# A change to a kernel

A Trainium2 kernel in raw Bass. Each change is traced through the code before it is run; then its result is given, and at the end why.

## The inputs

From the reference program:

~~~python
kernel_name = 'mk_xattn_ffn_d2_seqx_r8_51dac0'
~~~

The reference program's inputs, by name, type and shape:

~~~text
x: float32 [128, 64, 128]
ctx_1024: float32 [128, 64, 128]
L0_xattn_Wq: float32 [128, 128]
L0_xattn_bq: float32 [128]
L0_xattn_Wk: float32 [128, 128]
L0_xattn_bk: float32 [128]
L0_xattn_Wv: float32 [128, 128]
L0_xattn_bv: float32 [128]
L0_xattn_Wo: float32 [128, 128]
L0_xattn_bo: float32 [128]
L0_xattn_Wg: float32 [128, 1]
L0_xattn_ln_q_g: float32 [128]
L0_xattn_ln_q_b: float32 [128]
L0_xattn_ln_kv_g: float32 [128]
L0_xattn_ln_kv_b: float32 [128]
L0_xattn_ln_o_g: float32 [128]
L0_xattn_ln_o_b: float32 [128]
L0_ffn_w1_w: float32 [512, 128]
L0_ffn_w1_s: float32 [512]
L0_ffn_w2_w: float32 [512, 128]
L0_ffn_w2_s: float32 [512]
L0_ffn_h1_w: float32 [512, 512]
L0_ffn_h1_s: float32 [512]
L0_ffn_h2_w: float32 [512, 512]
L0_ffn_h2_s: float32 [512]
L0_ffn_w3_w: float32 [128, 512]
L0_ffn_w3_s: float32 [128]
L1_xattn_w_q: float32 [128, 128]
L1_xattn_b_q: float32 [128]
L1_xattn_w_k: float32 [128, 128]
L1_xattn_b_k: float32 [128]
L1_xattn_w_v: float32 [128, 128]
L1_xattn_b_v: float32 [128]
L1_xattn_w_o: float32 [128, 128]
L1_xattn_b_o: float32 [128]
L1_ffn_W1: float32 [128, 512]
L1_ffn_b1: float32 [512]
L1_ffn_W2: float32 [512, 128]
L1_ffn_b2: float32 [128]
~~~

## The kernel

This version passes the check below. Parts that the changes do not touch are left out, as marked.

~~~python
from contextlib import ExitStack
import concourse.bass as bass
from concourse import mybir
ALU = mybir.AluOpType
ACT = mybir.ActivationFunctionType
AX = mybir.AxisListType
F32 = mybir.dt.float32
F32R = mybir.dt.float32r
BF16 = mybir.dt.bfloat16
I32 = mybir.dt.int32
P = 128
EPS = 1e-5
HEADS = 16
HEAD_DIM = 8
SEQ = 64
PER_TILE = P // SEQ
PAIRS = HEADS // 2
PAIR_COLS = 32
UNROLL = 4
UNIT_TILES = 2
UNIT = UNIT_TILES * P
GROUPS = 4
SETS = HEADS // GROUPS
PARTS = 3
def wait(eng, sem, count):
    if isinstance(count, int) and count <= 0:
        return
    eng.wait_ge(sem, count)
def span(i, width):
    return slice(i * width, (i + 1) * width) if isinstance(i, int) else bass.ds(i * width, width)
class Steps:
    def __init__(self, total, lead, lag, unroll):
        self.total, self.first, self.last, self.unroll = total, -lead, total + lag, unroll
# ... lines 34 to 43 left out
    def on(self, i):
        return not isinstance(i, int) or 0 <= i < self.total
CHUNK_TILES = 4
CHUNK = CHUNK_TILES * P
class Front:
    def __init__(self, nc, ctx, name, slots):
        def sb(part, shape, dt=F32):
            return ctx.enter_context(nc.sbuf_tensor(f"{name}_{part}", shape, dt))
        def sem(part):
            return ctx.enter_context(nc.semaphore(f"{name}_{part}"))
        self.slots = slots
        self.stats = sb("stats", [P, slots, CHUNK_TILES, 6])
        self.moments = sb("moments", [P, slots, CHUNK_TILES, 2])
        self.spread = sb("spread", [P, slots, CHUNK_TILES])
        self.rstd = sb("rstd", [P, slots, CHUNK_TILES])
        self.normed = sb("normed", [P, slots, CHUNK_TILES, P])
        self.x_hi, self.x_lo = sb("x_hi", [P, slots, CHUNK], F32R), sb("x_lo", [P, slots, CHUNK], F32R)
        self.stats_chain = sem("stats_chain")
        self.spread_ready = sem("spread_ready")
        self.rstd_ready = sem("rstd_ready")
        self.norm_ready = sem("norm_ready")
        self.in_t_done = sem("in_t_done")
# ... lines 66 to 74 stand in the diff
def front_moments(nc, t, front, dve, i, s):
    for k in range(CHUNK_TILES):
        last = nc.vector.bn_aggr(front.moments[:, s, k, :], front.stats[:, s, k, :])
    last.then_inc(front.stats_chain, 1)
def front_spread(nc, t, front, dve, i, s):
    dve.wait_ge(front.stats_chain, 2 * i + 2)
    wait(dve, front.rstd_ready, i + 1 - front.slots)
    nc.vector.tensor_scalar(front.spread[:, s, :], front.moments[:, s, :, 1], EPS, None, ALU.add).then_inc(front.spread_ready, 1)
def front_power(nc, t, front, pool, i, s):
    pool.wait_ge(front.spread_ready, i + 1)
# ... lines 85 to 95 stand in the diff
    pe.wait_ge(front.norm_ready, i + 1)
    wait(pe, front.x_lo_ready, i)
    for k in range(CHUNK_TILES):
        last = nc.tensor.transpose(bank[:, k * P:(k + 1) * P], front.normed[:, s, k, :], t.ident[:, :])
    last.then_inc(front.in_t_done, 1)
def front_take_in(nc, t, front, act, i, s, bank):
    act.wait_ge(front.in_t_done, i + 1)
    wait(act, front.up_done, 4 * (i + 1 - front.slots))
    nc.scalar.activation(front.x_hi[:, s, :], bank, ACT.Copy).then_inc(front.x_hi_ready, 1)
def front_split_in(nc, t, front, dve, i, s, bank):
    dve.wait_ge(front.x_hi_ready, i + 1)
    nc.vector.tensor_tensor(front.x_lo[:, s, :], bank, front.x_hi[:, s, :].bitcast(F32), ALU.subtract).then_inc(front.x_lo_ready, 1)
COLS = {name: n for n, name in enumerate(("bq", "bk", "bv", "ln_q_g", "ln_q_b", "ln_kv_g", "ln_kv_b", "b_q", "b_k", "b_v", "Wg"))}
FF_GROUPS, FF0_GROUPS = 13, 11
FF_FIRST = 3
FF_RAW_TILE = 12
# ... lines 112 to 119 stand in the diff
        def sem(part):
            return ctx.enter_context(nc.semaphore(f"open_{part}"))
        self.wide = scratch[:, 0:3, :]
        self.ps = ps
        self.piece_row = ctx.enter_context(nc.sbuf_tensor("piece_row", [P, PER_TILE], F32))
        self.sums = ctx.enter_context(nc.sbuf_tensor("open_sums", [P, 2], F32))
# ... lines 126 to 138 left out
    first, last = (t.load_steps + [t.tiles])[n:n + 2]
    eng.dma_start(t.x[:, first * P:last * P], t.x_in[:, first * P:last * P]).then_inc(t.tiles_loaded[n], 16)
def open_scalar(nc, t, a, op, act):
    act.dma_start(t.cols[:, :], a["cols"]).then_inc(op.cols_loaded, 16)
# ... lines 143 to 156 left out
def split_weights_hi(nc, t, op, act, j):
    for g in SPLIT_STEPS.get(j, ()):
        act.wait_ge(op.ff_loaded[0 if g < FF_FIRST else 1], 16)
        nc.scalar.activation(t.w_hi[:, g, :], raw_weights(t, g), ACT.Copy).then_inc(op.hi_taken, 1)
def split_weights_lo(nc, t, op, dve, j):
    for g in SPLIT_STEPS.get(j, ()):
        dve.wait_ge(op.hi_taken, g + 1)
        nc.vector.tensor_tensor(t.w_lo[:, g, :], raw_weights(t, g), t.w_hi[:, g, :].bitcast(F32), ALU.subtract).then_inc(op.lo_taken, 1)
def open_gpsimd(nc, t, op, pool):
    nc.gpsimd.memset(t.ident[:, :], 0.0).then_inc(op.zeros_ready, 1)
# ... lines 167 to 177 left out
        last = engine.memset(t.v_by_head[b * SEQ:(b + 1) * SEQ, slots, :, c0:c0 + 1], 1.0)
# ... lines 179 to 183 left out
def open_tensor(nc, t, op, pe):
# ... lines 185 to 190 left out
    nc.tensor.matmul(op.ps[:, 3:4], op.wide[:, 2, :], t.cols[:, c["Wg"]:c["Wg"] + 1], start=True, stop=True).then_inc(op.bias_done, 1)
# ... lines 192 to 200 left out
        last = nc.tensor.matmul(op.ps[:, span(n, P)], op.wide[:, n, :], t.wa[:, n, 3, :], start=True, stop=True)
# ... lines 202 to 208 left out
        last = nc.vector.tensor_reduce(out=t.later[:, n:n + 1], in_=row_of[:, :, n + 1:, :], op=ALU.add, axis=AX.XYZ)
# ... lines 210 to 215 left out
def open_weights(nc, t, op, dve):
# ... lines 217 to 224 left out
    nc.vector.tensor_scalar(t.gate_nb[:, :], op.ps[:, 3:4], -1.0, None, ALU.mult).then_inc(op.chain, 1)
# ... lines 226 to 237 left out
def open_rows(nc, t, op, dve):
# ... lines 239 to 242 left out
    for n in range(2):
        nc.vector.tensor_tensor(t.rows[:, n, :], t.rows[:, n, :], op.ps[:, span(n, P)], ALU.add)
def attention(nc, t, a, layer, front):
    gated = layer == 0
    T = t.tiles
    N = T // UNIT_TILES
    wq, wk, wv, wo = (t.wa[:, layer, n, :] for n in range(4))
    NORMS = 2 if gated else 1
# ... lines 251 to 256 stand in the diff
        return min(count, N)
    def landed(i, slots, copies):
        return 16 * copies * (i // slots + 1)
    with ExitStack() as ctx:
        def sb(name, shape, dt=F32):
            return ctx.enter_context(nc.sbuf_tensor(f"{name}{layer}", shape, dt))
        def psum(name, n=1):
            return ctx.enter_context(nc.psum_tensor(f"{name}{layer}", [P, 512 * n], F32))
        def sem(name):
            return ctx.enter_context(nc.semaphore(f"{name}{layer}"))
        stats = sb("stats", [P, UNROLL, NORMS, UNIT_TILES, 6])
        moments = sb("moments", [P, UNROLL, NORMS, UNIT_TILES, 2])
        spread = sb("spread", [P, UNROLL, NORMS, UNIT_TILES])
        rstd = sb("rstd", [P, UNROLL, NORMS, UNIT_TILES])
        normed = sb("normed", [P, 2, NORMS, UNIT_TILES, P])
        turned = sb("turned", [P, TURNED, NORMS, UNIT])
# ... lines 273 to 279 left out
        prob_t = sb("prob_t", [P, 2, GROUPS, UNIT_TILES, SETS, SEQ])
        av = sb("av", [P, GROUPS, P])
        rden = sb("rden", [P, HEADS, PER_TILE])
        heads_out = sb("heads_out", [P, PER_TILE, P])
        out_t = sb("out_t", [P, UNIT])
        ctx_in = sb("ctx_in", [P, CTX, UNIT_TILES, P])
        if gated:
# ... lines 287 to 289 left out
            y_stats = sb("y_stats", [P, 2, UNIT_TILES, 6])
            y_moments = sb("y_moments", [P, UNROLL, UNIT_TILES, 2])
# ... lines 292 to 301 stand in the diff
        moments_ready = sem("moments_ready")
        pool_chain = sem("pool_chain")
        rstd_ready = sem("rstd_ready")
        normed_ready = sem("normed_ready")
        in_t_done = sem("in_t_done")
# ... lines 307 to 318 left out
        exp_done = sem("exp_done")
# ... lines 320 to 329 left out
        if gated:
# ... lines 331 to 340 left out
            lo_largest = sem("lo_largest")
            lo_row_ready = sem("lo_row_ready")
# ... lines 343 to 347 left out
        with nc.Block() as block:
            @block.tensor
            def _(pe):
                def half_step(turned_unit, turned_half, unit, half):
                    i = turned_unit
                    if on(i):
                        wait(pe, shift_landed[i % 2], landed(i, 2, PER_TILE))
                        wait(pe, top_ready, 2 * min(i + 2, N - 1) + turned_half + 1)
                        wait(pe, exp_done, 2 * (i - 1) + turned_half + 1)
# ... lines 357 to 361 left out
                    if on(unit):
# ... lines 363 to 365 left out
                        wait(pe, exp_done, 2 * (unit - 3) + half + 1)
                    for k in range(UNIT_TILES):
                        for b in range(PER_TILE):
                            at = slice((PER_TILE * k + b) * SEQ, (PER_TILE * k + b + 1) * SEQ)
                            for g in range(GROUPS):
                                rows = slice(32 * g, 32 * (g + 1))
                                out = ps_w[b * SEQ:(b + 1) * SEQ, g * 512 + k * 256:g * 512 + (k + 1) * 256]
                                if g // 2 == half and on(unit):
                                    score = nc.tensor.matmul(out, qk_t[rows, unit % QKT, 0, at], qk_sets[rows, unit % UNROLL, :, 1, at],
                                                             start=True, stop=True)
                                if g // 2 == turned_half and on(i):
                                    shifted = nc.tensor.matmul(out, qk_t[rows, i % QKT, 1, at], qk_sets[rows, i % UNROLL, :, 0, at],
                                                               start=False, stop=k == UNIT_TILES - 1)
                    if on(i):
                        shifted.then_inc(shifted_done, 1)
# ... lines 381 to 388 stand in the diff
                        for n in range(NORMS):
                            for k in range(UNIT_TILES):
# ... lines 391 to 396 stand in the diff
                    half_step(j - 2, 0, j, 1)
                    lead(j, 0)
                    i = j - 3
                    if on(i):
                        wait(pe, exp_done, 2 * (i + 1))
# ... lines 402 to 404 left out
                        for k in range(UNIT_TILES):
                            for g in range(GROUPS):
# ... lines 407 to 420 left out
                    if on(i):
# ... lines 422 to 430 left out
                        nc.tensor.matmul(ps_mid[:, UNIT:2 * UNIT], wk, from_ctx, start=True, stop=True).then_inc(qk_done, 1)
# ... lines 432 to 438 left out
                    if on(i):
# ... lines 440 to 442 left out
                        nc.tensor.transpose(ps_turn[:, 0:P], top_parts[:, i % 2, :, :, :].rearrange("p g c m -> p (g c m)"),
                                            t.ident[:, :]).then_inc(top_turned, 1)
# ... lines 445 to 460 left out
                    if on(i):
# ... lines 462 to 464 left out
                        if gated:
                            for k in range(UNIT_TILES):
                                last = nc.tensor.matmul(ps_mid[:, UNIT + k:UNIT + k + 1], turned[:, i % TURNED, 0, k * P:(k + 1) * P],
                                                        t.gate_col[:, :], start=True, stop=True)
                            last.then_inc(gate_done, 1)
                        for k in range(UNIT_TILES):
                            last = nc.tensor.matmul(ps_mid[:, k * P:(k + 1) * P], from_ctx[:, k * P:(k + 1) * P], wv, start=True, stop=True)
# ... lines 472 to 474 left out
                    if j == N + 2:
                        wait(pe, exp_done, 2 * N)
                        front_turn_in(nc, t, front, pe, 0, 0, ps_w[:, 0:CHUNK])
                if gated:
# ... lines 479 to 490 stand in the diff
                    wait(act, shifted_done, 2 * i + half + 1)
                    wait(act, pv_done, i - 1)
                    nc.scalar.activation(prob_t[:, i % 2, 2 * half:2 * half + 2, :, :, :].rearrange("p g k m q -> p (g k m q)"),
# ... lines 494 to 505 stand in the diff
                        exps(j - 2, 0)
                    i = j - 3
# ... lines 508 to 512 left out
                    if on(i):
                        act.wait_ge(heads_t_done, i + 1)
                        wait(act, y_done, i)
                        nc.scalar.activation(out_t[:, :].rearrange("p (k b q) -> p b k q", k=UNIT_TILES, b=PER_TILE),
                                             ps_turn[:, 0:UNIT].rearrange("p (b k q) -> p b k q", k=UNIT_TILES, b=PER_TILE),
# ... lines 518 to 536 left out
                    if on(i):
                        act.wait_ge(top_turned, i + 1)
                        nc.scalar.activation(rounded[:, 0, :], ps_turn[:, 0:P], ACT.Copy, scale=-1.0).then_inc(top_split, 1)
# ... lines 540 to 573 left out
                    if gated and j in LO_STEPS:
                        if j == N - 4:
                            act.wait_ge(normed_ready, N)
# ... lines 577 to 581 left out
                    if j == N + 2:
                        front_take_in(nc, t, front, act, 0, 0, ps_w[:, 0:CHUNK])
# ... lines 584 to 587 left out
                for j in range(-5, N + 5):
                    step(j)
            @block.gpsimd
            def _(pool):
                def step(j):
# ... lines 593 to 602 stand in the diff
                                last = nc.gpsimd.tensor_scalar(normed[:, i % 2, n, k, :], src, moments[:, s, n, k, 0:1],
# ... lines 604 to 626 stand in the diff
                    if gated and on(i):
                        pool.wait_ge(y_spread_ready, i + 1)
# ... lines 629 to 638 left out
                        nc.gpsimd.tensor_tensor(t.x[:, span(i, UNIT)], y_gain[:, i % 2, :, :].rearrange("p k d -> p (k d)"),
                                                t.x[:, span(i, UNIT)], ALU.add).then_inc(x_done, 1)
                    if j == N:
# ... lines 642 to 649 left out
            def _(dve):
                def highest(i, half):
                    wait(dve, scores_done, 2 * i + half + 1)
                    wait(dve, top_turned, i - 1)
                    nc.vector.tensor_reduce(out=top[:, i % 2, half, :], in_=bank_pair(half).rearrange("p (a q) -> p a q", q=SEQ),
                                            op=ALU.max, axis=AX.X).then_inc(top_ready, 1)
                def step(j):
# ... lines 657 to 659 left out
                    if gated and on(i):
                        dve.wait_ge(y_chain, 2 * i + 1)
                        for k in range(UNIT_TILES):
# ... lines 663 to 675 stand in the diff
                                last = nc.vector.bn_stats(stats[:, s, n, k, :], src)
                        last.then_inc(stats_chain, 1)
                    i = j - 5
                    if gated and on(i):
# ... lines 680 to 682 left out
                        nc.vector.scalar_tensor_tensor(out=y_spread[:, i % 2, :], in0=gate_sq[:, span(i, UNIT_TILES)], scalar=EPS,
                                                       in1=y_moments[:, i % UNROLL, :, 1], op0=ALU.mult, op1=ALU.add).then_inc(y_spread_ready, 1)
                        wait(dve, x_done, i - 1)
                        for k in range(UNIT_TILES):
                            last = nc.vector.scalar_tensor_tensor(out=y_gain[:, i % 2, k, :], in0=y[:, i % UNROLL, k, :],
                                                                  scalar=y_moments[:, i % UNROLL, k, 0:1],
# ... lines 689 to 697 stand in the diff
                        last.then_inc(moments_ready, 1)
                    if on(j + 1):
                        highest(j + 1, 0)
                    i = j
                    if on(i):
                        dve.wait_ge(top_split, 5 * i + 2)
                        nc.vector.scalar_tensor_tensor(out=rest[:, :], in0=rounded[:, 0, :], scalar=t.later[:, 0:1],
                                                       in1=ps_turn[:, 0:P], op0=ALU.mult, op1=ALU.add).then_inc(top_split, 1)
# ... lines 706 to 711 left out
                    if on(i):
# ... lines 713 to 718 left out
                        else:
                            dve.wait_ge(biased, i + 1)
                            nc.vector.tensor_tensor(t.x[:, span(i, UNIT)], ps_y[:, 0:UNIT], t.x[:, span(i, UNIT)], ALU.add).then_inc(y_taken, 1)
# ... lines 722 to 736 left out
                    if gated and on(i):
                        dve.wait_ge(y_taken, i + 1)
                        wait(dve, y_chain, 2 * i)
                        for k in range(UNIT_TILES):
                            last = nc.vector.bn_stats(y_stats[:, i % 2, k, :], y[:, i % UNROLL, k, :])
                        last.then_inc(y_chain, 1)
                    if j == N:
                        wait(dve, x_done if gated else y_taken, 2)
                        front_measure(nc, t, front, dve, 0, 0)
                        front_moments(nc, t, front, dve, 0, 0)
                        front_spread(nc, t, front, dve, 0, 0)
                    if j == N + 1:
                        front_normalise(nc, t, front, dve, 0, 0)
# ... lines 750 to 764 stand in the diff
                                last = nc.vector.tensor_scalar(normed[:, i % 2, n, k, :], src, moments[:, i % UNROLL, n, k, 0:1],
                                                               rstd[:, i % UNROLL, n, k:k + 1], ALU.subtract, ALU.mult)
                        last.then_inc(normed_ready, 1)
                    if gated:
                        if j == 0:
                            dve.wait_ge(op.zeros_ready, op.LATE_ZEROS)
                            value_ones(nc.vector, t, slice(FIRST_SLOTS, UNROLL)).then_inc(op.chain, 1)
# ... lines 772 to 777 left out
                for j in range(-5, N + 5):
# ... lines 779 to 784 left out
            def _(sp):
                def load_ctx(i):
# ... lines 787 to 789 left out
                    if gated:
                        wait(sp, normed_ready, i + 1 - CTX)
                        sp.dma_start(ctx_in[:, s, :, :].rearrange("p k d -> p (k d)"), t.ctx_in[:, span(i, UNIT)]).then_inc(ctx_landed[s], 16)
                    else:
                        wait(sp, v_done, i + 1 - CTX)
                        wait(sp, qk_done, i + 1 - CTX)
                        sp.dma_start(ctx_in[:, s, :, :].rearrange("p k d -> p (k d)"),
                                     t.ctx_t[:, span(i, UNIT)]).then_inc(ctx_landed[s], 16)
# ... lines 798 to 820 left out
                for j in range(-8, N + 5):
                    step(j)
def split_products(nc, out, w_hi, w_lo, x_hi, x_lo, first, last):
    if w_lo is not None:
        nc.tensor.matmul(out, w_lo, x_hi, start=first, stop=False)
    nc.tensor.matmul(out, w_hi, x_lo, start=first and w_lo is None, stop=False)
    return nc.tensor.matmul(out, w_hi, x_hi, start=False, stop=last)
def gated_feed_forward(nc, t, front):
    N = t.tiles // CHUNK_TILES
    steps = Steps(N, lead=2, lag=2, unroll=1)
# ... lines 831 to 836 stand in the diff
            return ctx.enter_context(nc.sbuf_tensor(f"g_{name}", shape, dt))
        def psum(name, n=1):
            return ctx.enter_context(nc.psum_tensor(f"g_{name}", [P, 512 * n], F32))
        def sem(name):
            return ctx.enter_context(nc.semaphore(f"g_{name}"))
        h = sb("h", [P, 2, CHUNK])
        silu = sb("silu", [P, 2, CHUNK])
# ... lines 844 to 851 stand in the diff
        act_ready = [sem(f"act_ready{n}") for n in range(LEVELS)]
        hi_ready = [sem(f"hi_ready{n}") for n in range(LEVELS)]
        lo_ready = [sem(f"lo_ready{n}") for n in range(LEVELS)]
        out_done = sem("out_done")
        out_taken = sem("out_taken")
# ... lines 857 to 863 stand in the diff
            @block.tensor
            def _(pe):
                def program(with_lo):
                    def w(g, cols):
                        return t.w_hi[:, g, cols], t.w_lo[:, g, cols] if with_lo else None
                    def up(i, outputs):
                        if not on(i):
                            return
                        pe.wait_ge(front.x_lo_ready, i + 1)
                        for o in outputs:
                            wait(pe, *((act_ready[0], 4 * i), (act_ready[1], 4 * i - 2),
                                       (act_ready[1], 4 * i), (act_ready[0], 4 * i + 1))[o])
                            for g in range(2):
                                last = split_products(nc, bank(pair(o) + g), *w(g, slice(o * P, (o + 1) * P)),
# ... lines 878 to 898 left out
                    def down(i):
                        if not on(i):
                            return
                        final = isinstance(i, int) and i + 1 >= N
# ... lines 903 to 905 left out
                        for c in range(4):
                            if final:
                                wait(pe, lo_ready[LEVELS - 1], 4 * i + c + 1)
                            last = split_products(nc, ps_out[:, :], *w(10, slice(c * P, (c + 1) * P)),
                                                  h_hi[LEVELS - 1][:, c, :], h_lo[LEVELS - 1][:, c, :], c == 0, c == 3)
                        last.then_inc(out_done, 1)
                    def turn_back(i):
                        if on(i):
                            pe.wait_ge(out_taken, i + 1)
                            for k in range(CHUNK_TILES):
# ... lines 916 to 922 stand in the diff
                        down(j - 1)
                        up(j + 1, (2, 3))
# ... lines 925 to 934 stand in the diff
                    if not on(i):
                        return
                    for o in range(4):
                        wait(act, done[level], 4 * i + o + 1)
                        wait(act, lo_ready[level], 4 * i + o - 1)
                        if o < 2:
                            if level == 1:
                                wait(act, lo_ready[2], 4 * i)
                            elif isinstance(i, int) and i + 1 >= N:
# ... lines 944 to 976 left out
                def step(j, u):
                    if ahead(j + 1):
                        front_take_in(nc, t, front, act, j + 1, 0, ps_in[:, :])
                    hidden(j, 1)
                    silu_stage(j + 1, after=j - 1)
                    hidden(j, 2)
                steps.run(act, step)
# ... lines 984 to 990 stand in the diff
            def _(dve):
                def split_lo(i, level, o):
# ... lines 993 to 1006 left out
                def residual(i):
                    if on(i):
                        dve.wait_ge(back_done, i + 1)
                        nc.vector.tensor_tensor(t.x[:, span(i, CHUNK)], ps_out[:, :], t.x[:, span(i, CHUNK)], ALU.add).then_inc(x_done, 1)
                def step(j, u):
                    if ahead(j + 1):
# ... lines 1013 to 1021 stand in the diff
                        for o in range(1, 4):
                            split_lo(j, 1, o)
                    product_stage(j + 1)
# ... lines 1025 to 1030 stand in the diff
                steps.run(dve, step)
def plain_feed_forward(nc, t, front):
    N = t.tiles // CHUNK_TILES
    steps = Steps(N, lead=3, lag=3, unroll=2)
    on = steps.on
    def ahead(i):
        return on(i) and not (isinstance(i, int) and i == 0)
    with ExitStack() as ctx:
        def sb(name, shape, dt=F32):
            return ctx.enter_context(nc.sbuf_tensor(f"p_{name}", shape, dt))
        def psum(name, n=1):
            return ctx.enter_context(nc.psum_tensor(f"p_{name}", [P, 512 * n], F32))
        def sem(name):
            return ctx.enter_context(nc.semaphore(f"p_{name}"))
# ... lines 1045 to 1052 stand in the diff
        h_ready = sem("h_ready")
        hi_ready = sem("hi_ready")
        lo_ready = sem("lo_ready")
# ... lines 1056 to 1061 left out
            return of[:, n * 512:(n + 1) * 512]
        with nc.Block() as block:
# ... lines 1064 to 1070 stand in the diff
                            wait(pe, h_ready, 4 * (j - 1) + o + 1)
                            last = split_products(nc, bank(ps, o), t.w_hi[:, FF0_GROUPS, cols], t.w_lo[:, FF0_GROUPS, cols],
                                                  front.x_hi[:, u, :], front.x_lo[:, u, :], True, True)
                            last.then_inc(up_done, 1)
                    if ahead(j + 1):
                        front_turn_in(nc, t, front, pe, j + 1, 1 - u, ps_in)
                    i, s = j - 1, 1 - u
                    if on(i):
                        wait(pe, lo_ready, 4 * i + 4)
                        wait(pe, out_taken, i - 1)
                        for c in range(4):
                            cols = slice(c * P, (c + 1) * P)
                            last = split_products(nc, bank(ps_out, s), t.w_hi[:, FF0_GROUPS + 1, cols], t.w_lo[:, FF0_GROUPS + 1, cols],
# ... lines 1084 to 1094 left out
            def _(act):
                def step(j, u):
# ... lines 1097 to 1103 left out
                    for o in range(5):
                        if on(j) and o < 4:
                            wait(act, up_done, 4 * j + o + 1)
                            wait(act, lo_ready, 4 * j + o - 3)
                            nc.scalar.activation(h[:, o, :], bank(ps, o), ACT.Relu, bias=t.b1[:, o:o + 1]).then_inc(h_ready, 1)
# ... lines 1109 to 1121 left out
            def _(dve):
# ... lines 1123 to 1126 left out
                def step(j, u):
                    i, s = j - 3, 1 - u
                    if on(i):
                        dve.wait_ge(back_done, i + 1)
                        nc.vector.tensor_tensor(t.x[:, span(i, CHUNK)], ps_back[:, :], t.x[:, span(i, CHUNK)], ALU.add).then_inc(x_done, 1)
# ... lines 1132 to 1152 left out
            def _(sp):
# ... lines 1154 to 1156 left out
                sp.wait_ge(stored, 16 * N)
class Tensors:
    pass
def two_layer_xattn_ffn(nc, a, out):
    with ExitStack() as ctx:
        def sb(name, shape, dt=F32):
            return ctx.enter_context(nc.sbuf_tensor(name, shape, dt))
# ... lines 1164 to 1169 left out
        t.ctx_in = a["ctx"]
        t.ident = sb("ident", [P, P])
# ... lines 1172 to 1177 left out
        t.qk_sets = sb("qk_sets", [P, UNROLL, SETS, 2, UNIT])
        t.shift = sb("shift", [P, 2, GROUPS * P], BF16)
# ... lines 1180 to 1185 stand in the diff
        t.gate_nb = sb("gate_nb", [P, 1])
        t.w_hi = sb("w_hi", [P, FF_GROUPS, 512], F32R)
# ... lines 1188 to 1193 stand in the diff
        t.cols = sb("cols", [P, a["cols"].shape[1]])
        n = len(COLS)
        t.s = t.cols[:, n:n + 16].rearrange("p (n o) -> p n o", o=4)
        t.s3, t.b1, t.b2 = t.cols[:, n + 16:n + 17], t.cols[:, n + 17:n + 21], t.cols[:, n + 21:n + 22]
# ... lines 1198 to 1248 left out
~~~

## The check

Each version is built for the chip and then run in the instruction-level simulator with its race detector on. The run must end, and the outputs must be finite and agree with the reference within bounds. A version can fail by a data race, a semaphore race, a deadlock, NaN or inf, wrong values, a read of memory that it has not written, or a refusal by the build. The simulator fills memory that was never written with NaN and refuses most reads of bytes that still belong to an earlier tile.

## Change 1, to the kernel above

~~~diff
--- before.py
+++ after.py
@@ -66,9 +66,10 @@
         self.x_hi_ready = sem("x_hi_ready")
         self.x_lo_ready = sem("x_lo_ready")
         self.up_done = sem("up_done")
-def front_measure(nc, t, front, dve, i, s):
+def front_measure(nc, t, front, dve, i, s, chunk=None):
+    chunk = i if chunk is None else chunk
     for k in range(CHUNK_TILES):
-        last = nc.vector.bn_stats(front.stats[:, s, k, :], t.x[:, span(i * CHUNK_TILES + k, P)])
+        last = nc.vector.bn_stats(front.stats[:, s, k, :], t.x[:, span(chunk * CHUNK_TILES + k, P)])
     last.then_inc(front.stats_chain, 1)
     dve.wait_ge(front.stats_chain, 2 * i + 1)
     wait(dve, front.norm_ready, i + 1 - front.slots)
@@ -85,11 +86,12 @@
     wait(pool, front.norm_ready, i + 1 - front.slots)
     nc.gpsimd.tensor_tensor(front.rstd[:, s, :], front.spread[:, s, :], t.minus_half[:, 0:CHUNK_TILES],
                             ALU.pow).then_inc(front.rstd_ready, 1)
-def front_normalise(nc, t, front, dve, i, s):
+def front_normalise(nc, t, front, dve, i, s, chunk=None):
+    chunk = i if chunk is None else chunk
     dve.wait_ge(front.rstd_ready, i + 1)
     wait(dve, front.in_t_done, i + 1 - front.slots)
     for k in range(CHUNK_TILES):
-        last = nc.vector.tensor_scalar(front.normed[:, s, k, :], t.x[:, span(i * CHUNK_TILES + k, P)],
+        last = nc.vector.tensor_scalar(front.normed[:, s, k, :], t.x[:, span(chunk * CHUNK_TILES + k, P)],
                                        front.moments[:, s, k, 0:1], front.rstd[:, s, k:k + 1], ALU.subtract, ALU.mult)
     last.then_inc(front.norm_ready, 1)
 def front_turn_in(nc, t, front, pe, i, s, bank):
@@ -112,8 +114,8 @@
 SPLIT_STEPS = {-2: range(0, 7), **{j: range(j + 4, j + 5) for j in range(3, 9)}}
 LATE_GROUPS = 7
 EARLY_UNITS = 3
-FILL = ({(-3, 0): 5, (-1, 1): 6, (1, 0): 2, (1, 1): 6},
-        {(-3, 0): 12, (-2, 0): 2, (-1, 1): 8, (0, 0): 2, (1, 0): 2, (1, 1): 6})
+FILL = ({(-3, 0): 4, (-2, 0): 2, (-1, 0): 2, (-1, 1): 13, (0, 1): 8, (1, 0): 2, (1, 1): 6},
+        {(-3, 0): 4, (-2, 0): 2, (-1, 0): 2, (-1, 1): 8, (0, 0): 2, (1, 0): 2, (1, 1): 6})
 FIRST_SLOTS = 2
 class Opening:
     def __init__(self, nc, ctx, scratch, ps):
@@ -251,6 +253,7 @@
     SEQS = UNIT_TILES * PER_TILE
     LO_STEPS = {N - 4: (0,), N - 3: (1,), N - 2: (2,), N - 1: (3,), N: (4, 5), N + 1: (6, 7)}
     TURNED, CTX, QKT = 3, 5, 5
+    READY = 0 if gated else 2
     def on(i):
         return 0 <= i < N
     def upto(count):
@@ -292,10 +295,10 @@
             y_spread = sb("y_spread", [P, 2, UNIT_TILES])
             y_scale = sb("y_scale", [P, UNROLL, UNIT_TILES])
             y_gain = sb("y_gain", [P, 2, UNIT_TILES, P])
-        ps_w = psum("ps_w", GROUPS)
+        ps_w = t.ps_w
         ps_av = psum("ps_av")
         ps_mid = psum("ps_mid")
-        ps_turn = psum("ps_turn")
+        ps_turn = t.ps_turn
         ps_y = psum("ps_y")
         ctx_landed = [sem(f"ctx_landed{s}_") for s in range(CTX)]
         stats_chain = sem("stats_chain")
@@ -381,8 +384,8 @@
                     if on(unit):
                         score.then_inc(scores_done, 1)
                 def turn_in(i, j):
-                    if on(i):
-                        pe.wait_ge(normed_ready, i + 1)
+                    if on(i) and i >= READY:
+                        pe.wait_ge(normed_ready, i + 1 - READY)
                         wait(pe, turned_taken, i)
                         wait(pe, out_t_ready, j - 3)
                         wait(pe, top_split, 5 * upto(j + 1) - 2)
@@ -391,6 +394,14 @@
                                 last = nc.tensor.transpose(ps_turn[:, (2 * n + k) * P:(2 * n + k + 1) * P],
                                                            normed[:, i % 2, n, k, :], t.ident[:, :])
                         last.then_inc(in_t_done, 1)
+                def first_products(outputs):
+                    pe.wait_ge(front.x_lo_ready, 1)
+                    pe.wait_ge(exp_done, 2 * N)
+                    for o in outputs:
+                        cols = slice(o * P, (o + 1) * P)
+                        last = split_products(nc, ps_w[:, o * 512:(o + 1) * 512], t.w_hi[:, FF0_GROUPS, cols], t.w_lo[:, FF0_GROUPS, cols],
+                                              front.x_hi[:, 0, :], front.x_lo[:, 0, :], True, True)
+                        last.then_inc(front.up_done, 1)
                 def lead(j, place):
                     keep_streaming(nc, t, ps_av[:, :], FILL[layer].get((j, place), 0))
                 def step(j):
@@ -479,12 +490,14 @@
                     open_tensor(nc, t, op, pe)
                 for j in range(-5, N + 5):
                     step(j)
+                    if not gated and j >= N + 3:
+                        first_products((0, 1) if j == N + 3 else (2, 3))
                     if gated and j == N + 3:
-                        pe.wait_ge(lo_largest, 1)
-                        nc.tensor.transpose(ps_mid[0:1, 0:P], t.lo_max[:, :], t.ident[:, :]).then_inc(lo_row_ready, 1)
+                        pe.wait_ge(lo_largest, 2)
+                        nc.tensor.transpose(ps_mid[0:1, 0:P], t.lo_none[:, :], t.ident[:, :]).then_inc(lo_row_ready, 1)
                 if gated:
-                    pe.wait_ge(lo_largest, 2)
-                    t.lo_bits = pe.value_load(t.lo_bits_row[0:1, 0:1].bitcast(I32))
+                    pe.wait_ge(lo_largest, 3)
+                    t.lows_absent = pe.value_load(t.lo_bits_row[0:1, 0:1].bitcast(I32))
             @block.scalar
             def _(act):
                 def exps(i, half):
@@ -494,12 +507,14 @@
                                          bank_pair(half), ACT.Exp).then_inc(exp_done, 1)
                 def take_turned(i):
                     if on(i):
-                        act.wait_ge(in_t_done, i + 1)
+                        if i >= READY:
+                            act.wait_ge(in_t_done, i + 1 - READY)
+                        at = 0 if i >= READY else i * UNIT
                         wait(act, qk_done, i + 1 - TURNED)
                         wait(act, v_done, i + 1 - TURNED)
                         if gated:
                             wait(act, gate_done, i + 1 - TURNED)
-                        nc.scalar.activation(turned[:, i % TURNED, :, :].rearrange("p n k -> p (n k)"), ps_turn[:, 0:NORMS * UNIT],
+                        nc.scalar.activation(turned[:, i % TURNED, :, :].rearrange("p n k -> p (n k)"), ps_turn[:, at:at + NORMS * UNIT],
                                              ACT.Copy).then_inc(turned_taken, 1)
                 def step(j):
                     if on(j - 2):
@@ -593,10 +608,10 @@
                     i = j + 4
                     if on(i) and i >= EARLY_UNITS:
                         s = i % UNROLL
-                        pool.wait_ge(rstd_ready, i + 1)
+                        pool.wait_ge(rstd_ready, i + 1 - READY)
                         if i == EARLY_UNITS:
-                            pool.wait_ge(normed_ready, EARLY_UNITS)
-                        wait(pool, in_t_done, i - 1)
+                            pool.wait_ge(normed_ready, EARLY_UNITS - READY)
+                        wait(pool, in_t_done, i - 1 - READY)
                         for n in range(NORMS):
                             for k in range(UNIT_TILES):
                                 src = ctx_in[:, i % CTX, k, :] if n else t.x[:, span(i * UNIT_TILES + k, P)]
@@ -604,23 +619,23 @@
                                                                rstd[:, s, n, k:k + 1], ALU.subtract, ALU.mult)
                         last.then_inc(normed_ready, 1)
                     i = j + 5
-                    if on(i):
+                    if on(i) and i >= READY:
                         s = i % UNROLL
-                        pool.wait_ge(moments_ready, i + 1)
-                        wait(pool, normed_ready, i - 3)
+                        pool.wait_ge(moments_ready, i + 1 - READY)
+                        wait(pool, normed_ready, i - 3 - READY)
                         if gated:
                             nc.gpsimd.tensor_scalar(spread[:, s, 0, :], moments[:, s, 0, :, 1], 1.0 + EPS, EPS * EPS, ALU.mult, ALU.add)
                             nc.gpsimd.tensor_scalar(spread[:, s, 1, :], moments[:, s, 1, :, 1], 1.0, EPS, ALU.mult, ALU.add).then_inc(pool_chain, 1)
                         else:
                             nc.gpsimd.tensor_scalar(spread[:, s, 0, :], moments[:, s, 0, :, 1], 1.0, EPS, ALU.mult, ALU.add).then_inc(pool_chain, 1)
-                        pool.wait_ge(pool_chain, i + 1)
+                        pool.wait_ge(pool_chain, i + 1 - READY)
                         nc.gpsimd.tensor_tensor(rstd[:, s, :, :], spread[:, s, :, :],
                                                 t.minus_half[:, 0:NORMS * UNIT_TILES].rearrange("p (n k) -> p n k", n=NORMS),
                                                 ALU.pow).then_inc(rstd_ready, 1)
                     if gated and j == 0:
                         pool.wait_ge(op.l1_loaded, 32)
                     if on(j):
-                        wait(pool, normed_ready, j + 1)
+                        wait(pool, normed_ready, j + 1 - READY)
                         rows = t.x[:, span(j, UNIT)].rearrange("p (k d) -> p k d", d=P)
                         nc.gpsimd.tensor_tensor(rows, rows, closing_row.unsqueeze(1).to_broadcast([P, UNIT_TILES, P]), ALU.add).then_inc(biased, 1)
                     i = j - 5
@@ -663,13 +678,13 @@
                             last = nc.vector.bn_aggr(y_moments[:, i % UNROLL, k, :], y_stats[:, i % 2, k, :])
                         last.then_inc(y_chain, 1)
                     i = j + 5
-                    if on(i):
+                    if on(i) and i >= READY:
                         s = i % UNROLL
                         if gated:
                             wait(dve, ctx_landed[i % CTX], landed(i, CTX, 1))
                             if i * UNIT_TILES in t.load_steps:
                                 wait(dve, t.tiles_loaded[t.load_steps.index(i * UNIT_TILES)], 16)
-                        wait(dve, normed_ready, i - 3)
+                        wait(dve, normed_ready, i - 3 - READY)
                         for n in range(NORMS):
                             for k in range(UNIT_TILES):
                                 src = ctx_in[:, i % CTX, k, :] if n else t.x[:, span(i * UNIT_TILES + k, P)]
@@ -689,9 +704,9 @@
                                                                   in1=t.ln_o_g[:, :], op0=ALU.subtract, op1=ALU.mult)
                         last.then_inc(y_gain_ready, 1)
                     i = j + 5
-                    if on(i):
+                    if on(i) and i >= READY:
                         s = i % UNROLL
-                        dve.wait_ge(stats_chain, i + 1)
+                        dve.wait_ge(stats_chain, i + 1 - READY)
                         for n in range(NORMS):
                             for k in range(UNIT_TILES):
                                 last = nc.vector.bn_aggr(moments[:, s, n, k, :], stats[:, s, n, k, :])
@@ -750,15 +765,17 @@
                     if gated and j == N + 2:
                         dve.wait_ge(lo_summed, 8)
                         nc.vector.tensor_reduce(out=t.lo_max[:, :], in_=t.lo_sum[:, :], op=ALU.max, axis=AX.X).then_inc(lo_largest, 1)
+                        dve.wait_ge(lo_largest, 1)
+                        nc.vector.tensor_scalar(t.lo_none[:, :], t.lo_max[:, :], 0.0, None, ALU.is_equal).then_inc(lo_largest, 1)
                     if gated and j == N + 3:
                         dve.wait_ge(lo_row_ready, 1)
-                        nc.vector.tensor_reduce(out=t.lo_bits_row[:, :], in_=ps_mid[0:1, 0:P], op=ALU.max, axis=AX.X).then_inc(lo_largest, 1)
+                        nc.vector.tensor_reduce(out=t.lo_bits_row[:, :], in_=ps_mid[0:1, 0:P], op=ALU.min, axis=AX.X).then_inc(lo_largest, 1)
                     if j == N + 2:
                         front_split_in(nc, t, front, dve, 0, 0, ps_w[:, 0:CHUNK])
                     i = j + 4
-                    if on(i) and i < EARLY_UNITS:
-                        dve.wait_ge(rstd_ready, i + 1)
-                        wait(dve, in_t_done, i - 1)
+                    if READY <= i < EARLY_UNITS:
+                        dve.wait_ge(rstd_ready, i + 1 - READY)
+                        wait(dve, in_t_done, i - 1 - READY)
                         for n in range(NORMS):
                             for k in range(UNIT_TILES):
                                 src = ctx_in[:, i % CTX, k, :] if n else t.x[:, span(i * UNIT_TILES + k, P)]
@@ -831,6 +848,8 @@
     on = steps.on
     def ahead(i):
         return on(i) and not (isinstance(i, int) and i == 0)
+    def following(i):
+        return isinstance(i, int) and i == N
     LEVELS = 3
     with ExitStack() as ctx:
         def sb(name, shape, dt=F32):
@@ -844,8 +863,8 @@
         h_hi = [sb(f"h_hi{n}", [P, 4, CHUNK], F32R) for n in range(LEVELS)]
         h_lo = [sb(f"h_lo{n}", [P, 4, CHUNK], F32R) for n in range(LEVELS)]
         out_t = sb("out_t", [P, CHUNK])
-        ps = psum("ps", 6)
-        ps_in = psum("ps_in")
+        ps_more = psum("ps_more", 2)
+        ps_in = t.ps_turn
         ps_out = psum("ps_out")
         done = [front.up_done, sem("done1"), sem("done2")]
         silu_ready = sem("silu_ready")
@@ -857,7 +876,7 @@
         back_done = sem("back_done")
         x_done = sem("x_done")
         def bank(n):
-            return ps[:, n * 512:(n + 1) * 512]
+            return t.ps_w[:, n * 512:(n + 1) * 512] if n < GROUPS else ps_more[:, (n - GROUPS) * 512:(n - GROUPS + 1) * 512]
         def pair(o):
             return (4, 0, 2, 4)[o]
         with nc.Block() as block:
@@ -916,7 +935,7 @@
                                 last = nc.tensor.transpose(ps_out[:, k * P:(k + 1) * P], out_t[:, k * P:(k + 1) * P], t.ident[:, :])
                             last.then_inc(back_done, 1)
                     def step(j, u):
-                        if ahead(j + 1):
+                        if ahead(j + 1) or following(j + 1):
                             front_turn_in(nc, t, front, pe, j + 1, 0, ps_in)
                         middle(j, 1)
                         up(j + 1, (0, 1))
@@ -925,10 +944,10 @@
                         turn_back(j - 1)
                         middle(j, 2)
                     steps.run(pe, step)
-                with pe.If(t.lo_bits):
+                with pe.If(t.lows_absent):
+                    program(with_lo=False)
+                with pe.Else():
                     program(with_lo=True)
-                with pe.Else():
-                    program(with_lo=False)
             @block.scalar
             def _(act):
                 def hidden(i, level):
@@ -984,7 +1003,7 @@
             @block.gpsimd
             def _(pool):
                 def step(j, u):
-                    if ahead(j + 2):
+                    if ahead(j + 2) or following(j + 2):
                         front_power(nc, t, front, pool, j + 2, 0)
                 steps.run(pool, step)
             @block.vector
@@ -1013,9 +1032,11 @@
                         front_split_in(nc, t, front, dve, j + 1, 0, ps_in[:, :])
                     if ahead(j + 2):
                         front_measure(nc, t, front, dve, j + 2, 0)
+                    if following(j + 2):
+                        front_measure(nc, t, front, dve, N, 0, chunk=0)
                     if on(j):
                         split_lo(j, 1, 0)
-                    if ahead(j + 2):
+                    if ahead(j + 2) or following(j + 2):
                         front_moments(nc, t, front, dve, j + 2, 0)
                         front_spread(nc, t, front, dve, j + 2, 0)
                     if on(j):
@@ -1025,6 +1046,8 @@
                     residual(j - 1)
                     if ahead(j + 2):
                         front_normalise(nc, t, front, dve, j + 2, 0)
+                    if following(j + 2):
+                        front_normalise(nc, t, front, dve, N, 0, chunk=0)
                     if on(j):
                         for o in range(4):
                             split_lo(j, 2, o)
@@ -1045,8 +1068,8 @@
         h = sb("h", [P, 4, CHUNK])
         h_hi, h_lo = sb("h_hi", [P, 2, 4, CHUNK], F32R), sb("h_lo", [P, 2, 4, CHUNK], F32R)
         out_t = sb("out_t", [P, 2, CHUNK])
-        ps = psum("ps", 4)
-        ps_in = psum("ps_in")
+        ps = t.ps_w
+        ps_in = t.ps_turn
         ps_out = psum("ps_out", 2)
         ps_back = psum("ps_back")
         up_done = front.up_done
@@ -1064,7 +1087,7 @@
             @block.tensor
             def _(pe):
                 def step(j, u):
-                    if on(j):
+                    if ahead(j):
                         wait(pe, front.x_lo_ready, j + 1)
                         for o in range(4):
                             cols = slice(o * P, (o + 1) * P)
@@ -1180,6 +1203,8 @@
         t.v_by_head = sb("v_by_head", [P, UNROLL, UNIT_TILES * HEADS, PAIR_COLS])
         t.wa = sb("wa", [P, 2, 4, P])
         t.qk_bias = sb("qk_bias", [P, 2, 2])
+        t.ps_w = ctx.enter_context(nc.psum_tensor("ps_w", [P, 512 * GROUPS], F32))
+        t.ps_turn = ctx.enter_context(nc.psum_tensor("ps_turn", [P, 512], F32))
         t.rows = sb("rows", [P, 4, P])
         t.bias_row, t.ln_o_g, t.ln_o_b = t.rows[:, 0:2, :], t.rows[:, 2, :], t.rows[:, 3, :]
         t.gate_col = sb("gate_col", [P, 1])
@@ -1188,6 +1213,7 @@
         t.w_lo = sb("w_lo", [P, FF_GROUPS, 512], F32R)
         t.lo_sum = sb("lo_sum", [P, 8])
         t.lo_max = sb("lo_max", [P, 1])
+        t.lo_none = sb("lo_none", [P, 1])
         t.lo_bits_row = sb("lo_bits", [1, 1])
         t.load_steps = [0, 4, FF_RAW_TILE, FF_RAW_TILE + 4 * LATE_GROUPS]
         t.tiles_loaded = [ctx.enter_context(nc.semaphore(f"tiles_loaded{n}")) for n in range(len(t.load_steps))]
~~~

### Trace

1. Hunks in order.
 - `front_measure`, `front_normalise`: a `chunk` argument picks the `t.x` columns; counts still follow `i`.
 - `FILL`: other counts of dummy products into `ps_av`, with new places (-2,0), (-1,0), (0,1) in layer 0.
 - `READY`: 0 in layer 0, 2 in layer 1.
 - `ps_w`, `ps_turn` become `t.ps_w` (4 banks) and `t.ps_turn` (1 bank), held for the whole kernel.
 - `turn_in`, stats, moments, spread, rstd and normalise skip units below READY, and `take_turned` skips only its `in_t_done` wait for them; their counts drop by READY.
 - `first_products`: layer 1's PE writes the four `ps_w` banks and raises `front.up_done`.
 - Low-part flag: new `t.lo_none`, `lo_largest` now reaches 3, the `If` branches swap.
 - `gated_feed_forward`: `following` runs front index N on chunk 0; `ps_in` is `t.ps_turn`; `bank(n)` is split.
 - `plain_feed_forward`: borrowed banks, and chunk 0's up products skipped.

2. PSUM total. Kernel-wide: 4 + 1 = 5 banks. Attention adds `ps_av`, `ps_mid`, `ps_y`: 8. Gated adds `ps_more` (2) and `ps_out` (1): 8. Plain adds `ps_out` (2) and `ps_back` (1): 8. The Trainium skill gives 8 banks of 2 KiB, so all phases fit exactly. `bank(n)` with `pair(o)+g`: pair 4 gives `ps_more` banks 0 and 1; pairs 0 and 2 give `t.ps_w` 0..3. No pair straddles the two tensors.

3. Does `following` fire? It needs a Python int. `on` returns True for a symbolic index, so j = N-2 cannot be symbolic: `ahead(j + 2)` there would run chunk N. With lead=2 and unroll=1 that step must be peeled, and N-1 likewise. `Steps.run` is left out, but a symbolic N-2 would already have broken the earlier version.

4. Front index N, slots 1 (the gated code uses slot 0 only). DVE at j = N-2: `front_measure(N, chunk=0)` waits `stats_chain` 2N+1, its own increment, and `norm_ready` N. `front_moments` brings 2N+2; `front_spread` waits that and `rstd_ready` N. Pool at j = N-2 runs `front_power(N)` on `spread_ready` N+1. `front_normalise` waits `rstd_ready` N+1 and `in_t_done` N. PE turned chunk N-1 at its step N-2, so N is reached. PE at j = N-1 waits `norm_ready` N+1 and `x_lo_ready` N. The last split-in, chunk N-1, happens in DVE step N-2 and follows ACT's read through `x_hi_ready`. Both readers of the bank have therefore finished. No cycle: the pattern is that of any other chunk.

5. Is chunk 0 of `t.x` final when measured? `residual(0)` is issued at j = 1, far earlier than N-2. Same-engine order alone does not make a DVE read after a write safe, by the Trainium skill. Is there a semaphore path? `ps_out` is a single bank: `down`, then ACT's read, then `turn_back`, then `residual`. The PE must not rewrite it before `x_done`, and DVE later waits `back_done`. The wait at the head of `down` lies in left-out lines 903-905, so the full path cannot be quoted. The bank's own reuse requires such a wait, and later `back_done` waits carry the order to DVE. No printed line shows a break.

6. Contents: `front_turn_in` puts tile k at columns k*128. Unit 0 is tiles 0,1 at 0..255; unit 1 is tiles 2,3 at 256..511. `at = i * UNIT` reads 0 and 256, width NORMS*256 = 256 in layer 1. The front computes var + EPS, pow, subtract and multiply; layer 1 computes var*1.0 + EPS with the same tail. The values agree.

7. ACT reads `ps_turn` for units 0 and 1 with no wait. What orders it after the PE's transposes? The two sit in different `nc.Block`s. Memory of freed phase tensors already passes between engines across those boundaries, and the earlier layer 1 read `t.x` there without a wait for the residual. The block boundary is thus the synchronisation already relied on.

8. Can a PE write disturb units 0 and 1 before they are taken? `turn_in(2, ...)` waits `turned_taken` 2, so both are copied. Top transposes also write `ps_turn[:, 0:P]`. `turn_in` waits `top_split` at `5 * upto(j + 1) - 2`, so it sits after unit j's top in step j. The call index is left out; normalising uses j+4, and scores of unit j+1 are read by `highest(j + 1, 0)` in step j, so taking unit 1 belongs before step 0's top. No printed line contradicts this.

9. Shifted counts in layer 1. Unit 2: stats raises `stats_chain` to 1, waited as 2+1-2 = 1; moments, pool_chain, rstd likewise 1. DVE normalises unit 2 only (READY <= i < 3). Pool unit 3 waits `normed_ready` 1 and `in_t_done` 0. Unit 4, slot 0, waits `in_t_done` 1, unit 2's turn. Unit 6 reuses slot 2 and waits `normed_ready` 1, unit 2. Last unit: N-READY increments, waited as N-2. The printed SP and ACT waits on `normed_ready` are under `gated`, where READY is 0.

10. Bias on units 0 and 1: `wait(pool, normed_ready, j + 1 - READY)` is dropped for j = 0, 1. Their only normalising reads were in the earlier block, and DVE's add still waits `biased`. So the missing wait guards nothing left.

11. `first_products`: runs at j = N+3 (o 0,1) and N+4 (o 2,3). `x_lo_ready` 1 shows that bank 0's ACT and DVE reads ended; `exp_done` 2N frees all score banks. Weights: `SPLIT_STEPS` reaches group 12 at j = 8 in layer 0, so group 11 exists. `up_done` gets 4. Plain ACT waits 1..4 for j = 0, and `ahead(j)` prevents a second count. For j = 1 the PE waits `h_ready` o+1, so each bank is read first. `front_take_in(2)` waits `up_done` 4, correct before rewriting `x_hi` slot 0.

12. Flag: max (1), wait 1, `is_equal` 0.0 into `lo_none` (2); PE waits 2, transposes exact 0/1; DVE min (3); PE waits 3. The bits are nonzero only if every partition has no low part, so the swapped branches match. `lo_none` is [P,1] SBUF, written before the read.

13. `FILL`: every new place precedes the already used (1,1), and `ps_av` first serves real work for unit j-3 at step 3. In layer 0 the bank behind `op.ps` is assigned in left-out lines, so a clash there can be neither shown nor excluded.

14. Weighing: no printed count, bank or operand fails. The riskiest new access is ACT's unwaited read of `t.ps_turn` in layer 1. The block boundary closes it on the write side, and `wait(pe, turned_taken, i)` against overwriting. What remains is a race in unseen lines. The forecast is a pass.

Verdict before the run: it passes the check (chance of passing: 82 in 100).

### Result

The version passed the check. It also gave the right result on a Trainium2 chip.

## Why change 1 passed

A near version read memory that it had not written, or went out of bounds:

~~~text
RuntimeError: Attempt to read data for psum tensor ps_turn1 (id: 12) accessed memory that's potentially conflicting with
  - g_ps_in (line 858, 
~~~

From that version to this one:

~~~diff
--- before.py
+++ after.py
@@ -296,8 +296,8 @@
             y_scale = sb("y_scale", [P, UNROLL, UNIT_TILES])
             y_gain = sb("y_gain", [P, 2, UNIT_TILES, P])
-        ps_w = psum("ps_w", GROUPS)
+        ps_w = t.ps_w
         ps_av = psum("ps_av")
         ps_mid = psum("ps_mid")
-        ps_turn = psum("ps_turn")
+        ps_turn = t.ps_turn
         ps_y = psum("ps_y")
         ctx_landed = [sem(f"ctx_landed{s}_") for s in range(CTX)]
@@ -864,6 +864,6 @@
         h_lo = [sb(f"h_lo{n}", [P, 4, CHUNK], F32R) for n in range(LEVELS)]
         out_t = sb("out_t", [P, CHUNK])
-        ps = psum("ps", 6)
-        ps_in = psum("ps_in")
+        ps_more = psum("ps_more", 2)
+        ps_in = t.ps_turn
         ps_out = psum("ps_out")
         done = [front.up_done, sem("done1"), sem("done2")]
@@ -877,5 +877,5 @@
         x_done = sem("x_done")
         def bank(n):
-            return ps[:, n * 512:(n + 1) * 512]
+            return t.ps_w[:, n * 512:(n + 1) * 512] if n < GROUPS else ps_more[:, (n - GROUPS) * 512:(n - GROUPS + 1) * 512]
         def pair(o):
             return (4, 0, 2, 4)[o]
@@ -1069,6 +1069,6 @@
         h_hi, h_lo = sb("h_hi", [P, 2, 4, CHUNK], F32R), sb("h_lo", [P, 2, 4, CHUNK], F32R)
         out_t = sb("out_t", [P, 2, CHUNK])
-        ps = psum("ps", 4)
-        ps_in = psum("ps_in")
+        ps = t.ps_w
+        ps_in = t.ps_turn
         ps_out = psum("ps_out", 2)
         ps_back = psum("ps_back")
@@ -1204,4 +1204,6 @@
         t.wa = sb("wa", [P, 2, 4, P])
         t.qk_bias = sb("qk_bias", [P, 2, 2])
+        t.ps_w = ctx.enter_context(nc.psum_tensor("ps_w", [P, 512 * GROUPS], F32))
+        t.ps_turn = ctx.enter_context(nc.psum_tensor("ps_turn", [P, 512], F32))
         t.rows = sb("rows", [P, 4, P])
         t.bias_row, t.ln_o_g, t.ln_o_b = t.rows[:, 0:2, :], t.rows[:, 2, :], t.rows[:, 3, :]
~~~

Layer 1 no longer normalises or turns units 0 and 1 itself. The gated feed-forward does it as front index N: `front_turn_in(nc, t, front, pe, j + 1, 0, ps_in)` at j = N-1 writes 512 columns, and layer 1's `take_turned` reads columns 0 to 255 and 256 to 511, with no `in_t_done` wait because i < READY. The data therefore has to survive the end of one phase and be read in the next.

What makes this hold is one tensor for both phases: `t.ps_turn` is allocated once at kernel level, and `ps_in = t.ps_turn` and `ps_turn = t.ps_turn` are names for it.

The near version gave each phase its own `psum("ps_in")` and `psum("ps_turn")`. Its message says that a read of `ps_turn1` met memory "potentially conflicting with" `g_ps_in`: the bytes still belonged to the other tensor. The reader is likely the activation in `take_turned` for unit 0, the first without a layer 1 transpose before it. The ownership rule comes from the check and the message.

Before overwriting, `wait(pe, turned_taken, i)` makes unit 2's transposes wait until both units are copied. The counts follow: unit 2 is layer 1's first normalised unit and waits for 2+1-2 = 1.

The trace in hindsight. The forecast was right. Step 7 with step 2 decided it, but incompletely: step 2 records that `t.ps_turn` is kernel-wide and uses this only for the bank total, and step 7 asks only about ordering. Neither asks whose tensor the bytes belong to, which is what the near version failed on. Step 3 (`Steps.run`), step 5 (head of `down`), step 8 (index of the `turn_in` call) and step 13 (`op.ps`, first use of `ps_av`) rest on left-out lines. The pass settles, for the simulator's race detector, the unwaited read across the block boundary, the `following` step and the dummy products. The separate chip run gave the right result.

To carry over. When a change lets one phase consume in PSUM what an earlier phase produced, check that both names refer to a single allocation that outlives both phases, and then that the first overwrite waits for the last carried-over read.
